# A change to a kernel

A Trainium2 kernel in raw Bass. Each change is traced through the code before it is run; then its result is given, and at the end why.

## The inputs

The reference program's inputs, by name, type and shape:

~~~text
x: float32 [16, 64, 256]
ctx_2048: float32 [16, 64, 256]
mask_BxS2_bk0: bool [16, 64]
g_xattn: float32 [2]
g_ffn: float32 [2]
L0_xattn_w: float32 [256]
L0_xattn_u: float32 [256]
L0_ffn_w_gate_up: float32 [2048, 256]
L0_ffn_w_proj: float32 [256, 1024]
L1_ffn_weight: float32 [256, 256]
L1_ffn_weight_scale: float32 []
L1_ffn_bias: float32 [256]
~~~

## The kernel

This version passes the check below. Parts that the changes do not touch are left out, as marked.

~~~python
from contextlib import ExitStack
import concourse.bass as bass
from concourse import mybir
from concourse.alu_op_type import AluOpType as ALU
ACT = mybir.ActivationFunctionType
AX_X = mybir.AxisListType.X
F32 = mybir.dt.float32
BF16 = mybir.dt.bfloat16
FP16 = mybir.dt.float16
U16 = mybir.dt.uint16
U32 = mybir.dt.uint32
U8 = mybir.dt.uint8
P = 128
LN_EPS = 1e-5
# ... lines 15 to 21 stand in the diff
FP8_MAX = 448.0
FP8_SCALE_MIN = 1e-7
# ... lines 24 to 26 left out
def gated_blocks(nc, x, ctx_in, mask, g_xattn, g_ffn, w_decay, u_bonus, w_gate_up, w_proj,
                 w_lin, w_lin_scale, b_lin, out):
    B, T, C = x.shape
    H = w_proj.shape[1]
    NTOK = B * T
    TILES = NTOK // P
    CHUNKS = 2
    TPC = TILES // CHUNKS
    CT = TPC * P
    BPC = B // CHUNKS
    CH = C // P
    HT = H // P
    RG = 4
    PAIRS = 6
    UNITS = 2 * TILES
# ... lines 42 to 51 stand in the diff
    assert (C, T, H, CT) == (256, 64, 1024, 512)
    with ExitStack() as ctx:
        def sb(name, shape, dt=F32):
            return ctx.enter_context(nc.sbuf_tensor(name, shape, dt))
        def sem(name):
            return ctx.enter_context(nc.semaphore(name))
        ps = ctx.enter_context(nc.psum_tensor("ps", [P, 8, 512], F32))
        xs = sb("xs", [P, TILES, C])
        ctx_sb = sb("ctx_sb", [P, TILES, C])
        xn = sb("xn", [P, TILES, C])
        ctxT = sb("ctxT", [P, CH, NTOK])
        wgu_raw = sb("wgu_raw", [P, RG, 4, C])
        wp_raw = sb("wp_raw", [P, 2, H])
        wlin_raw = sb("wlin_raw", [P, 2, C])
        wT = sb("wT", [P, PAIRS, 1024], BF16)
        wabs = sb("wabs", [P, PAIRS, 1024], BF16)
        wscale = sb("wscale", [P, PAIRS, 1024], BF16)
        wmask = sb("wmask", [P, 2, 1024], BF16)
# ... lines 70 to 81 stand in the diff
        minus_half = sb("minus_half", [P, TPC])
        t_row = sb("t_row", [GUARD_ROWS, CT], BF16)
        ngrow = sb("ngrow", [1, C])
        ngres = sb("ngres", [1, C])
        ngres2 = sb("ngres2", [1, C], BF16)
        ngparts = sb("ngparts", [GUARD_ROWS, C], BF16)
# ... lines 88 to 92 left out
        tg = sb("tg", [P, 4])
        dec = sb("dec", [P, CH, BPC * (T + 1)])
        kv = sb("kv", [P, CHUNKS * CH, 2, BPC, T + 1])
# ... lines 96 to 100 left out
        ve = sb("ve", [P, 4, TILES])
        rstd = sb("rstd", [P, 4, TILES])
        nmean = sb("nmean", [P, TILES])
        shift = sb("shift", [P, TILES])
        xhi = sb("xhi", [P, CHUNKS, CH, CT], FP16)
        xlo = sb("xlo", [P, CHUNKS, CH, CT], FP16)
        gmax_all = sb("gmax_all", [P, 2])
# ... lines 108 to 118 left out
        neg_ident = sb("neg_ident", [P, P], FP16)
# ... lines 120 to 129 left out
        E = sb("E", [P, TILES, P])
# ... lines 131 to 147 left out
        ET = wp_raw[:, 0, :]
# ... lines 149 to 152 left out
        xq = wabs[:, 0:2, :]
# ... lines 154 to 158 left out
        in_wlin = sem("in_wlin")
        in_wu = sem("in_wu")
# ... lines 161 to 167 stand in the diff
        xleft_ps = sem("xleft_ps")
        in_gates = sem("in_gates")
# ... lines 170 to 175 left out
        spread_0 = sem("spread_0")
# ... lines 177 to 184 left out
        GV_ready = sem("GV_ready")
# ... lines 186 to 188 left out
        G_ready = sem("G_ready")
# ... lines 190 to 195 left out
        yT_ready = sem("yT_ready")
        res_ready = [sem(f"res_ready{i}") for i in range(4)]
        mv_ready = [sem(f"mv_ready{i}") for i in range(4)]
        ve_ready = sem("ve_ready")
        rstd_ready = [sem(f"rstd_ready{i}") for i in range(4)]
        xn_ready = [sem(f"xn_ready{i}") for i in range(4)]
        xn_ready_act = sem("xn_ready_act")
# ... lines 203 to 206 left out
        wT_ready = sem("wT_ready")
        wabs_ready = sem("wabs_ready")
        wsum_ps = sem("wsum_ps")
        wsc_ready = sem("wsc_ready")
        wmag_ready = sem("wmag_ready")
        wq_ready = sem("wq_ready")
        gmax_done = sem("gmax_done")
# ... lines 214 to 216 left out
        xnT_ps = sem("xnT_ps")
        xhi_ready = sem("xhi_ready")
        xlo_ready = sem("xlo_ready")
# ... lines 220 to 228 left out
        neg_ready = sem("neg_ready")
# ... lines 230 to 269 left out
        def unit(n):
            if n < 2 * TPC:
                return n % TPC, n // TPC
            return n // 2, n % 2
        def proj_at(i):
# ... lines 275 to 280 stand in the diff
        def by_half(a):
            return a.rearrange("p (c t) -> p c t", c=CH)
# ... lines 283 to 290 left out
        def _(sp):
            for n, (t0, t1) in enumerate(X_PIECES):
                sp.dma_start(xs[:, t0:t1, :], x_t[:, t0:t1, :]).then_inc(in_x[n], 16)
                if n == 1:
                    sp.dma_start(ctx_sb[:, 0:TPC, :], ctx_t[:, 0:TPC, :]).then_inc(in_ctx[0], 16)
            for g in ROW_GROUPS[:2]:
                sp.dma_start(wgu_raw[:, g, :, :], wgu_t[g]).then_inc(in_wgu[g], 16)
            sp.dma_start(ctx_sb[:, TPC:TILES, :], ctx_t[:, TPC:TILES, :]).then_inc(in_ctx[1], 16)
# ... lines 299 to 310 left out
        def _(pool):
            own = [0]
            def link(ins):
                own[0] += 1
                ins.then_inc(own_p, 1)
                pool.wait_ge(own_p, own[0])
            pool.memset(ident[:, :], 0.0).then_inc(ident_0, 1)
            pool.wait_ge(ident_0, 1)
            pool.affine_select(out=ident[:, :], in_=ident[:, :], compare_op=ALU.not_equal, fill=1.0, base=0,
                               pattern=[[-1, P]], channel_multiplier=1).then_inc(ident_ready, 1)
            pool.memset(minus_half[:, :], -0.5)
            pool.iota(t_row[:, :], pattern=[[0, BPC], [1, T]], base=0, channel_multiplier=0,
                      allow_small_or_imprecise_dtypes=True).then_inc(const_ready, 1)
            pool.memset(kv.rearrange("p k w b t -> p (k w b) t")[:, :, 0:1], 0.0).then_inc(edges_ready, 1)
# ... lines 325 to 338 stand in the diff
                link(pool.tensor_scalar(ve[:, stage, tiles], mv[:, stage, tiles, 1], LN_EPS, 1.0, ALU.add, ALU.mult))
                pool.tensor_tensor(rstd[:, stage, tiles], ve[:, stage, tiles], minus_half[:, 0:n],
# ... lines 341 to 356 stand in the diff
            pool.tensor_scalar(bias_g[:, :], bias_bc[:, :], tg[:, 3:4], 0.0, ALU.mult, ALU.add).then_inc(bias_ready, 1)
            def weight_part(n):
                if n == 0:
                    pool.wait_ge(wl_f, 1)
                    ins = pool.tensor_scalar(wl_parts[:, 0, :, :], wl[:, :, :], 1.0, 0.0, ALU.mult, ALU.add)
                elif n == 1:
                    ins = pool.tensor_tensor(wl_res[:, 0, :, :], wl[:, :, :], wl_parts[:, 0, :, :], ALU.subtract)
                elif n == 2:
                    ins = pool.tensor_scalar(wl_parts[:, 1, :, :], wl_res[:, 0, :, :], 1.0, 0.0, ALU.mult, ALU.add)
                else:
                    ins = pool.tensor_tensor(wl_parts[:, 2, :, :], wl_res[:, 0, :, :], wl_parts[:, 1, :, :], ALU.subtract)
                ins.then_inc(wl_ready, 1)
            def mean_square(q):
                first, n = PARTS[q]
                tiles = slice(first, first + n)
                pool.wait_ge(sq_ready, 2 * (first + n))
                link(pool.tensor_tensor(msum[:, tiles], ssq[:, 0, tiles], ssq[:, 1, tiles], ALU.add))
                link(pool.tensor_scalar(msq[:, tiles], msum[:, tiles], 1.0 / H, rms_eps[:, 0:1], ALU.mult, ALU.add))
# ... lines 375 to 381 stand in the diff
                weight_part(n)
            mean_square(0)
            power(2, 0, 4, 2)
            mean_square(1)
            power(2, 4, 2, 3)
# ... lines 387 to 400 left out
        def _(act):
# ... lines 402 to 406 left out
            act.preload_act_table_set("exp_and_others")
            act.wait_ge(gates_ps, 1)
            act.activation(tg[:, :], ps[:, 6, 0:4], ACT.Tanh).then_inc(tg_ready, 1)
# ... lines 410 to 416 stand in the diff
                act.activation(dec[:, c, :], dec_ones[:, :], ACT.Copy, scale=decay[:, c:c + 1]).then_inc(dec_ready, 1)
            def front_values(h):
                for c in range(CH):
                    act.wait_ge(vT_ready, CH * h + c + 1)
                    act.activation(ctxT[:, c, h * CT:(h + 1) * CT], ps[:, 2 + c, :], ACT.Copy).then_inc(ctxT_ready, 1)
            def front_keys(h):
                if h == 0:
                    act.wait_ge(edges_ready, 1)
                for c in range(CH):
                    k = CH * h + c
                    kps = ps[:, c, :].rearrange("p (b t) -> p b t", t=T)
                    act.wait_ge(kT_ready, k + 1)
                    act.activation(kv[:, k, 0, :, 1:T + 1], kps, ACT.Exp).then_inc(G_ready, 1)
            def invert(k):
                act.wait_ge(den_ready, k + 1)
                act.activation(den[:, k, :], den[:, k, :], ACT.Ln).then_inc(ln_den, 1)
# ... lines 433 to 439 stand in the diff
                ins.then_inc(xn_ready_act, 1)
            def weights_in(p):
                act.wait_ge(wT_ps, p + 1)
                act.activation(wT[:, p, :], ps[:, 4 + 2 * (p % 2):6 + 2 * (p % 2), :].rearrange("p a b -> p (a b)"), ACT.Copy).then_inc(wT_ready, 1)
            def rest_in(n):
                p = QUANT_ORDER[n]
# ... lines 446 to 459 stand in the diff
            weights_in(1)
# ... lines 461 to 476 stand in the diff
                act.wait_ge(gate_ps, n + 1)
                if n >= 2:
# ... lines 479 to 484 left out
            def h_high(n):
                act.wait_ge(hT_ps, n + 1)
                act.activation(hhi[:, n % 2, :], ps[:, 3, :], ACT.Copy).then_inc(hhi_ready, 1)
            def h_low(n):
                act.wait_ge(left_ps, n + 1)
                act.activation(hlo[:, n % 2, :], ps[:, 3, :], ACT.Copy).then_inc(hlo_ready, 1)
# ... lines 491 to 495 left out
            def channels_in(out, q, ps_sem, done):
                first, n = PARTS[q]
                for k, bank in enumerate(SPACE[q]):
# ... lines 499 to 501 left out
                    act.activation(out[:, :, t0:t0 + m * P],
                                   ps[:, bank, 0:CH * m * P].rearrange("p (c t) -> p c t", c=CH), ACT.Copy).then_inc(done, 1)
# ... lines 504 to 510 left out
            def attn_in(q):
                first, n = PARTS[q]
                act.wait_ge(ET_ps, q + 1)
                act.activation(ET[:, first * P:(first + n) * P], ps[:, SPACE[q][-1], 0:n * P], ACT.Copy).then_inc(ET_ready, 1)
            for n in range(UNITS):
# ... lines 516 to 528 left out
                if n == 5:
                    act.preload_act_table_set("natural_log_exp_and_others")
                    invert(2)
# ... lines 532 to 540 stand in the diff
            h_high(UNITS - 1)
            h_low(UNITS - 1)
            act.preload_act_table_set("natural_log_exp_and_others")
# ... lines 544 to 548 left out
            channels_in(qT, 3, qT_ps, qT_ready)
            attn_in(1)
# ... lines 551 to 557 stand in the diff
            channels_in(xn3T, 2, xn3T_ps, xn3T_ready)
            channels_in(xn3T, 3, xn3T_ps, xn3T_ready)
            act.wait_ge(xn3T_ready, 5)
            act.wait_ge(finv_ready, 1)
            def over_scale(out, k, done):
                act.activation(out, xn3T[:, :, 2 * k * P:2 * (k + 1) * P], ACT.Copy,
# ... lines 564 to 568 left out
            for k in range(4):
                act.wait_ge(lin_ps, k + 1)
                act.activation(res[:, 2 * k:2 * k + 2, :].rearrange("p i c -> p (i c)"), ps[:, LAST_BANK[k], :], ACT.Copy).then_inc(fin_ready, 1)
        @block.tensor
        def _(pe):
# ... lines 574 to 582 left out
            def front_keys(h):
                pe.wait_ge(xn_ready[0], h + 1)
# ... lines 585 to 587 left out
                for c in range(CH):
                    if h > 0:
                        pe.wait_ge(G_ready, CH * (h - 1) + c + 1)
# ... lines 591 to 593 left out
                    mm = pe.matmul(ps[:, c, :], ngparts[0:GUARD_ROWS, c * P:(c + 1) * P], t_row[0:GUARD_ROWS, :],
                                   start=False, stop=True, skip_group_check=True)
                    mm.then_inc(kT_ready, 1)
            def weight_transposes(p):
# ... lines 598 to 604 left out
                bank = 4 + 2 * (p % 2)
                for a in range(2):
                    for i in range(4):
# ... lines 608 to 612 left out
                        t = pe.transpose(ps[:, bank + a, i * P:(i + 1) * P], src, ident[:, :])
                t.then_inc(wT_ps, 1)
            def weight_sums(p):
# ... lines 616 to 629 stand in the diff
                if n == 0:
                    pe.wait_ge(wT_ready, PAIRS)
                    pe.wait_ge(spread_ready, 1)
# ... lines 633 to 653 stand in the diff
                pe.wait_ge(amax_ready, 1)
                pe.transpose(ps[:, 7, 0:P], amax1[:, :].broadcast_to([P, P]), ident[:, :]).then_inc(aspread_ps, 1)
            def y_back(h):
                pe.wait_ge(y_ready, CH * (h + 1))
                if h == 0:
                    pe.wait_ge(ctxT_ready, CHUNKS * CH)
                else:
                    pe.wait_ge(rest_ready, PAIRS)
                    pe.wait_ge(wl_f, 1)
                for i in range(TPC):
                    for c in range(CH):
                        o = (i % 2) * C + c * P
# ... lines 666 to 685 stand in the diff
                    pe.wait_ge(xn_ready[2], q + 1)
                elif q == 0:
                    pe.wait_ge(xn_ready_act, 3)
                else:
                    pe.wait_ge(xn_ready[3], q)
                m = min(2, n)
                for k, bank in enumerate(SPACE[q]):
                    for c in range(CH):
                        for i in range(m):
                            o = (c * m + i) * P
                            t = pe.transpose(ps[:, bank, o:o + P], xn[:, first + 2 * k + i, c * P:(c + 1) * P], ident[:, :])
                    t.then_inc(ready, 1)
            def products(n, up):
                i, f = unit(n)
                h, o = i // TPC, (i % TPC) * P
                bank = 1 + n % 2 if up else 0
                for c in range(CH):
                    w = wT[:, 2 * f + up, c * 512:(c + 1) * 512]
                    pe.matmul(ps[:, bank, :], xhi[:, h, c, o:o + P], w, start=(c == 0), stop=False)
                    mm = pe.matmul(ps[:, bank, :], xlo[:, h, c, o:o + P], w, start=False, stop=(c == CH - 1))
                return mm
# ... lines 707 to 718 stand in the diff
            def up(n):
                if n == 0:
                    pe.wait_ge(wq_ready, WQ_UP[0])
                if n == TPC:
# ... lines 723 to 734 left out
            def h_left(n):
                pe.wait_ge(hhi_ready, n + 1)
                pe.matmul(ps[:, 3, :], neg_ident[:, :], hhi[:, n % 2, :], start=False, stop=True,
                          skip_group_check=True).then_inc(left_ps, 1)
            def project(n):
                i, f = unit(n)
                if n == 0:
                    pe.wait_ge(gmax_done, 1)
                    pe.wait_ge(wT_ready, PAIRS)
# ... lines 744 to 746 left out
                if n == 8:
                    pe.wait_ge(res_ready[2], 1)
                if n == 12:
                    pe.wait_ge(res_ready[2], 2)
# ... lines 751 to 753 left out
                for j in range(4):
                    for part, first in ((hhi, True), (hlo, False)):
                        mm = pe.matmul(proj_at(i), part[:, n % 2, j * P:(j + 1) * P],
# ... lines 757 to 759 left out
                if f == 1:
                    mm.then_inc(proj_ps, 1)
            def scores(q):
                first, n = PARTS[q]
                pe.wait_ge(qT_ready, sum(len(SPACE[r]) for r in range(q + 1)))
                for i in range(n):
                    for s in range(2):
                        r = (first + i) * P + 64 * s
                        for c in range(CH):
                            mm = pe.matmul(ps[64 * s:64 * s + 64, SPACE[q][0], i * T:(i + 1) * T],
                                           qT[:, c, r:r + 64], ctxT[:, c, r:r + 64],
                                           start=(c == 0), stop=(c == CH - 1))
                mm.then_inc(sc_ps, 1)
# ... lines 773 to 779 left out
            def attend(q):
                first, n = PARTS[q]
                pe.wait_ge(ET_ready, q + 1)
                for i in range(n):
                    mm = pe.matmul(part_tile(q, i), ET[:, (first + i) * P:(first + i + 1) * P],
                                   ctx_sb[:, first + i, :], start=True, stop=True)
                mm.then_inc(att_ps, 1)
            def linear_weight():
                pe.wait_ge(in_wlin, 16)
                pe.wait_ge(rest_ready, PAIRS)
# ... lines 790 to 794 left out
            def residual_back(k):
                pe.wait_ge(res_ready[3], (1, 1, 2, 4)[k])
# ... lines 797 to 803 left out
                for i in range(2):
                    pe.matmul(ps[:, LAST_BANK[k], i * C:(i + 1) * C], ident[:, :], bias_g[:, :], start=(i == 0), stop=False,
                              skip_group_check=True)
                for i in range(2):
                    pe.matmul(ps[:, LAST_BANK[k], i * C:(i + 1) * C], ident[:, :], res[:, 2 * k + i, :], start=False, stop=False,
                              skip_group_check=True)
            def keep_warm(n, bank, data):
# ... lines 811 to 817 stand in the diff
                t = pe.transpose(ps[:, 5, 2 * c:2 * c + 2], wu_row[0:2, c * P:(c + 1) * P], ident[0:2, 0:2])
            t.then_inc(wu_ps, 1)
            pe.wait_ge(in_gates, 48)
# ... lines 821 to 826 stand in the diff
            pe.wait_ge(tg_ready, 2)
            weight_transposes(0)
            weight_transposes(1)
            front_values(1)
# ... lines 831 to 844 stand in the diff
            keep_warm(WARM_FFN, 0, wabs)
            for n in range(UNITS + 2):
# ... lines 847 to 861 left out
                if n == 4:
                    linear_weight()
# ... lines 864 to 870 stand in the diff
                    scores(0)
                if n == 16:
# ... lines 873 to 898 left out
            for k in range(4):
                pe.wait_ge(xq_ready[k == 3], 1 if k == 3 else k + 1)
                for i in range(2):
                    n = 2 * k + i
                    for c in range(CH):
                        for part in range(3):
                            mm = pe.matmul(ps[:, LAST_BANK[k], i * C:(i + 1) * C], xq[:, c, n * P:(n + 1) * P],
                                           wl_parts[:, part, c, :], start=False, stop=(c == CH - 1 and part == 2),
                                           skip_group_check=True)
                mm.then_inc(lin_ps, 1)
        @block.vector
        def _(dve):
            own = [0]
            def step(ins):
                own[0] += 1
                ins.then_inc(own_v, 1)
                return own[0]
            def after(count):
                dve.wait_ge(own_v, count)
            def ln_stats(stage, first, n):
                last = None
                for i in range(first, first + n):
                    if stage == 0 and (i, i + 2) in X_PIECES:
                        dve.wait_ge(in_x[i // 2], 16)
                    now = step(dve.bn_stats(stats[:, i, :], res[:, i, :]))
                    if i > first:
                        after(last)
                        step(dve.bn_aggr(mv[:, stage, i - 1, :], stats[:, i - 1, :]))
                    last = now
                after(last)
                dve.bn_aggr(mv[:, stage, first + n - 1, :], stats[:, first + n - 1, :]).then_inc(mv_ready[stage], 1)
            def ln_apply(stage, first, n, count):
                dve.wait_ge(mv_ready[stage], count)
                dve.wait_ge(rstd_ready[stage], count)
                for i in range(first, first + n):
# ... lines 934 to 948 stand in the diff
                scan.then_inc(scan_ready, 1)
            def wkv_bonus(k):
                c = k % CH
                dve.wait_ge(scan_ready, k + 1)
                for w in range(2):
                    ins = dve.scalar_tensor_tensor(out=ratio[:, w, k, :].rearrange("p (b t) -> p b t", t=T),
                                                   in0=kv[:, k, w, :, 1:T + 1], scalar=gain[:, c:c + 1],
# ... lines 956 to 962 stand in the diff
                dve.wait_ge(inv_ready, k + 1)
                dve.tensor_tensor(y[:, k, :], y[:, k, :], den[:, k, :], ALU.mult).then_inc(y_ready, 1)
            def residual(stage, first, n, src, coef, count):
                for i in range(n):
                    ins = dve.scalar_tensor_tensor(out=res[:, first + i, :], in0=src(i),
                                                   scalar=coef(first + i), in1=res[:, first + i, :],
# ... lines 969 to 990 stand in the diff
                dve.wait_ge(wmag_ready, n + 1)
                dve.scalar_tensor_tensor(out=wT[:, p, :].bitcast(U32), in0=wT[:, p, :].bitcast(U32), scalar=sign_bits[:, 0:1],
                                         in1=wmask[:, b, :].bitcast(U32), op0=ALU.bitwise_and,
                                         op1=ALU.bitwise_or).then_inc(wq_ready, 1)
            def quant_here_0(p):
                n = QUANT_ORDER.index(p)
                b = n % 2
                dve.wait_ge(rest_ready, n + 1)
                if n >= 2:
                    dve.wait_ge(wq_ready, n - 1)
                dve.tensor_tensor(wsign[:, b, :], wscale[:, p, :], wabs[:, p, :], ALU.is_lt).then_inc(own_mask, 1)
                dve.tensor_tensor(wmask[:, b, :], wabs[:, p, :], wscale[:, p, :], ALU.add).then_inc(own_mask, 1)
            def quant_here_1(p):
                n = QUANT_ORDER.index(p)
                b = n % 2
                dve.wait_ge(own_mask, 2 * n + 2)
                dve.tensor_tensor(wmask[:, b, :], wmask[:, b, :], wsign[:, b, :], ALU.mult).then_inc(wmag_ready, 1)
            def quant_here(p):
                quant_here_0(p)
                quant_here_1(p)
            def ffn_mul(n):
# ... lines 1012 to 1017 left out
                dve.scalar_tensor_tensor(out=hbuf[:, b, :], in0=ps[:, 1 + b, :], scalar=pscale[:, 0:1],
                                         in1=sil[:, b, :], op0=ALU.mult, op1=ALU.mult).then_inc(h_ready, 1)
# ... lines 1020 to 1023 left out
            def softmax_in(q):
                first, n = PARTS[q]
                tiles = slice(first, first + n)
                dve.wait_ge(sc_ps, q + 1)
                dve.scalar_tensor_tensor(out=sc[:, tiles, :].rearrange("p i m -> p (i m)"), in0=ps[:, SPACE[q][0], 0:n * T],
                                         scalar=float(C) ** -0.5,
                                         in1=mask_add[:, tiles, :].rearrange("p i m -> p (i m)"),
                                         op0=ALU.mult, op1=ALU.add).then_inc(sc_read, 1)
# ... lines 1032 to 1036 left out
            def softmax_out(q):
                first, n = PARTS[q]
                tiles = slice(first, first + n)
# ... lines 1040 to 1044 left out
            def attn_out(q):
                first, n = PARTS[q]
                dve.wait_ge(att_ps, q + 1)
                residual(3, first, n, lambda j: part_tile(q, j), lambda i: scoef[:, i:i + 1], q + 1)
            def part_stats(stage, q):
                ln_stats(stage, *PARTS[q])
            def part_apply(stage, q):
                ln_apply(stage, *PARTS[q], q + 1)
            def greatest(q):
                first, n = PARTS[q]
                if q == 0:
                    dve.wait_ge(xn_ready_act, 3)
                else:
                    dve.wait_ge(xn_ready[3], q)
                return step(dve.tensor_reduce(amax[:, q:q + 1], xn[:, first:first + n, :].rearrange("p i c -> p (i c)"),
                                              AX_X, ALU.max, apply_absolute_value=True))
            dve.memset(sign_bits[:, :], 0x80008000)
            dve.memset(ngparts[:, :], 0.0).then_inc(guard_rows, 1)
            dve.memset(group_sum[:, :, :], 0.0).then_inc(group_0, 1)
# ... lines 1064 to 1081 stand in the diff
                after(step(dve.reciprocal(prod[:, :], pexp[:, :])))
                after(step(dve.tensor_scalar(pscale[:, :], prod[:, :], 0.25, None, ALU.mult)))
                dve.tensor_scalar(rms_eps[:, :], pscale[:, :], pscale[:, 0:1], RMS_EPS, ALU.mult, ALU.mult)
            ln_stats(0, 0, TPC)
# ... lines 1086 to 1091 left out
            dve.tensor_scalar(ngrow[:, :], wu_row[0:1, :], -1.0, 0.0, ALU.mult, ALU.min).then_inc(guard_rows, 1)
# ... lines 1093 to 1107 left out
            ln_stats(0, TPC, TPC)
            ln_apply(0, 0, TPC, 1)
            ln_apply(0, TPC, TPC, 2)
            wkv(0)
# ... lines 1112 to 1149 stand in the diff
                    quant_sign(5)
                if n == 5:
# ... lines 1152 to 1161 stand in the diff
                    ffn_out(0, 2, 0, 1)
                    ln_stats(2, 0, 2)
                if n == 10:
                    ffn_out(2, 2, 0, 2)
                    ln_stats(2, 2, 2)
# ... lines 1167 to 1202 left out
            dve.tensor_reduce(amax1[:, :], amax[:, :], AX_X, ALU.max).then_inc(amax_ready, 1)
            dve.wait_ge(aspread_ps, 1)
            dve.tensor_reduce(amax_all[:, :], ps[:, 7, 0:P], AX_X, ALU.max).then_inc(amax_done, 1)
# ... lines 1206 to 1260 left out
~~~

## The check

Each version is built for the chip and then run in the instruction-level simulator with its race detector on. The run must end, and the outputs must be finite and agree with the reference within bounds. A version can fail by a data race, a semaphore race, a deadlock, NaN or inf, wrong values, a read of memory that it has not written, or a refusal by the build. The simulator fills memory that was never written with NaN and refuses most reads of bytes that still belong to an earlier tile.

## Change 1, to the kernel above

~~~diff
--- before.py
+++ after.py
@@ -15,7 +15,7 @@
 RMS_EPS = 2.0 ** -23
 GROUP = 64
 SCALE_MIN = 1e-8
-WARM_UP = 32
+WARM_UP = 10
 WARM_FFN = 8
 WARM_LAST = 10
 BONUS_CAP = 60.0
@@ -42,10 +42,15 @@
     PARTS = [(0, 4), (4, 2), (6, 1), (7, 1)]
     SPACE = [(6, 7), (4,), (5,), (0,)]
     LAST_BANK = [1, 2, 3, 6]
+    X_PARTS = [(0, 2), (2, 2), (4, 2), (6, 2)]
     XN_BANKS = [(2, 3), (6, 7)]
     GU_PAIRS = 4
     QUANT_ORDER = [0, 1, 4, 2, 3, 5]
-    SCALE_ROWS = 16
+    SCALE_ROWS = 24
+    SCALE_ROW = [0, 8, 4, 12, 16, 20]
+    BLOCKS = SCALE_ROWS // 2
+    WARM_FRONT = 10
+    WARM_ROWS = 16
     GUARD_ROWS = 65
     X_PIECES = [(0, 2), (2, 4), (4, 8)]
     WQ_GATE, WQ_UP, WQ_PROJ = [1, 4], [2, 5], [3, 6]
@@ -70,12 +75,11 @@
         wsign = sb("wsign", [P, 2, 1024], BF16)
         ident = sb("ident", [P, P])
         sign_bits = sb("sign_bits", [P, 1], U32)
-        group_sum = sb("group_sum", [P, 8, SCALE_ROWS], BF16)
-        group_spread = sb("group_spread", [SCALE_ROWS, 8, P], BF16)
+        group_sum = sb("group_sum", [P, BLOCKS, SCALE_ROWS], BF16)
+        group_spread = sb("group_spread", [SCALE_ROWS, BLOCKS, P], BF16)
         neg_bf = sb("neg_bf", [P, P], BF16)
-        scales = sb("scales", [SCALE_ROWS, 2, 512], BF16)
-        scale_max = sb("scale_max", [8, 2])
-        scale_tops = sb("scale_tops", [P, 8])
+        scales = sb("scales", [SCALE_ROWS, 512], BF16)
+        scale_max = sb("scale_max", [16, 1])
         wu_row = sb("wu_row", [2, C])
         gate_row = sb("gate_row", [1, 5])
         dec_ones = sb("dec_ones", [P, BPC * (T + 1)])
@@ -161,7 +165,7 @@
         wu_ps = sem("wu_ps")
         gates_ps = sem("gates_ps")
         scale_max_ready = sem("scale_max_ready")
-        tops_ready = sem("tops_ready")
+        shift_ready = sem("shift_ready")
         spread_ready = sem("spread_ready")
         rest_ps = sem("rest_ps")
         rest_ready = sem("rest_ready")
@@ -275,6 +279,8 @@
             bank = (4, 4, 5, 5, 4, 4, 5, 0)[i]
             o = 0 if i >= 6 else (i % 2) * C
             return ps[:, bank, o:o + C]
+        def xn_bank(k):
+            return ps[:, XN_BANKS[k // 2][k % 2], :].rearrange("p (c t) -> p c t", c=CH)
         def part_tile(q, j):
             o = (j % 2) * C
             return ps[:, SPACE[q][j // 2], o:o + C]
@@ -325,14 +331,21 @@
             pool.memset(dec_ones[:, :], 1.0).then_inc(dec_0, 1)
             pool.wait_ge(dec_0, 1)
             pool.memset(dec_ones.rearrange("p (b t) -> p b t", t=T + 1)[:, :, 0:1], 0.0).then_inc(dec_0, 1)
+            pool.memset(group_spread[:, :, :], 0.0).then_inc(spread_0, 1)
+            pool.wait_ge(spread_0, 1)
+            spread = group_spread.rearrange("m k (s c) -> m k s c", s=2)
+            pool.affine_select(out=spread, in_=spread, compare_op=ALU.not_equal, fill=1.0, base=0,
+                               pattern=[[-2, BLOCKS], [-1, 2], [0, 64]], channel_multiplier=1).then_inc(spread_ready, 1)
             def power_and_shift(stage, first, n, count):
                 tiles = slice(first, first + n)
                 pool.wait_ge(mv_ready[stage], count)
                 link(pool.tensor_scalar(ve[:, stage, tiles], mv[:, stage, tiles, 1], LN_EPS, 1.0, ALU.add, ALU.mult))
-                link(pool.tensor_tensor(rstd[:, stage, tiles], ve[:, stage, tiles], minus_half[:, 0:n], ALU.pow))
+                pool.tensor_tensor(rstd[:, stage, tiles], ve[:, stage, tiles], minus_half[:, 0:n],
+                                   ALU.pow).then_inc(rstd_ready[stage], 1)
                 link(pool.tensor_scalar(nmean[:, tiles], mv[:, stage, tiles, 0], -1.0, 0.0, ALU.mult, ALU.add))
+                pool.wait_ge(rstd_ready[stage], count)
                 pool.tensor_tensor(shift[:, tiles], nmean[:, tiles], rstd[:, stage, tiles],
-                                   ALU.mult).then_inc(rstd_ready[stage], 1)
+                                   ALU.mult).then_inc(shift_ready, 1)
             def power(stage, first, n, count):
                 tiles = slice(first, first + n)
                 pool.wait_ge(mv_ready[stage], count)
@@ -341,16 +354,11 @@
                                    ALU.pow).then_inc(rstd_ready[stage], 1)
             power(0, 0, TPC, 1)
             power(0, TPC, TPC, 2)
-            pool.memset(group_spread[:, :, :], 0.0).then_inc(spread_0, 1)
-            pool.wait_ge(spread_0, 1)
-            spread = group_spread.rearrange("m k (s c) -> m k s c", s=2)
-            pool.affine_select(out=spread, in_=spread, compare_op=ALU.not_equal, fill=1.0, base=0,
-                               pattern=[[-2, 8], [-1, 2], [0, 64]], channel_multiplier=1).then_inc(spread_ready, 1)
-            pool.memset(E[:, :, :], 0.0)
+            power_and_shift(1, 0, TPC, 1)
             pool.wait_ge(in_mask, 32)
             link(pool.tensor_scalar(mask_f[:, :, :], mask_u8[:, :, :], 1.0, 0.0, ALU.mult, ALU.add))
             pool.tensor_scalar(mask_add[:, :, :], mask_f[:, :, :], -1.0, MASKED, ALU.add, ALU.mult).then_inc(const_ready, 1)
-            power_and_shift(1, 0, TPC, 1)
+            pool.memset(E[:, :, :], 0.0)
             pool.wait_ge(tg_ready, 2)
             pool.tensor_tensor(wls_tg[:, :], wls[:, :], tg[:, 3:4], ALU.mult).then_inc(wls_ready, 1)
             pool.wait_ge(in_bias, 16)
@@ -375,7 +383,8 @@
                 link(pool.tensor_tensor(rinv[:, tiles], msq[:, tiles], minus_half[:, 0:n], ALU.pow))
                 pool.tensor_scalar(rcoef[:, tiles], rinv[:, tiles], tg[:, 2:3], 0.0, ALU.mult,
                                    ALU.add).then_inc(rms_ready, 1)
-            power_and_shift(1, TPC, TPC, 2)
+            power(1, 4, 2, 2)
+            power(1, 6, 2, 3)
             for n in range(4):
                 if n > 0:
                     pool.wait_ge(wl_ready, n)
@@ -410,7 +419,6 @@
             act.activation(wls[:, :], ps[:, 6, 4:5], ACT.Copy).then_inc(tg_ready, 1)
             act.wait_ge(cols_ready, 2)
             act.activation(exp_out[:, :], exp_in[:, :], ACT.Exp).then_inc(decay_exp, 1)
-            act.preload_act_table_set("natural_log_exp_and_others")
             act.wait_ge(dec_0, 2)
             act.wait_ge(decay_exp, 1)
             for c in range(CH):
@@ -433,7 +441,7 @@
                 act.wait_ge(ln_den, k + 1)
                 act.activation(den[:, k, :], den[:, k, :], ACT.Exp, scale=-1.0).then_inc(inv_ready, 1)
             def ln_apply(stage, first, n, count):
-                act.wait_ge(rstd_ready[stage], count)
+                act.wait_ge(shift_ready, count)
                 for i in range(first, first + n):
                     ins = act.activation(xn[:, i, :], res[:, i, :], ACT.Identity, scale=rstd[:, stage, i:i + 1],
                                          bias=shift[:, i:i + 1])
@@ -446,14 +454,14 @@
                 act.wait_ge(rest_ps, n + 1)
                 act.activation(wscale[:, p, :].rearrange("p (a b) -> p a b", a=2), ps[:, 6:8, :],
                                ACT.Copy).then_inc(rest_ready, 1)
-            def xn_high(h):
-                for c in range(CH):
-                    act.wait_ge(xnT_ps, CH * h + c + 1)
-                    act.activation(xhi[:, h, c, :], ps[:, XN_BANKS[h][c], :], ACT.Copy).then_inc(xhi_ready, 1)
-            def xn_low(h):
-                for c in range(CH):
-                    act.wait_ge(xleft_ps, CH * h + c + 1)
-                    act.activation(xlo[:, h, c, :], ps[:, XN_BANKS[h][c], :], ACT.Copy).then_inc(xlo_ready, 1)
+            def xn_high(k):
+                h, o = X_PARTS[k][0] // TPC, (X_PARTS[k][0] % TPC) * P
+                act.wait_ge(xnT_ps, k + 1)
+                act.activation(xhi[:, h, :, o:o + 2 * P], xn_bank(k), ACT.Copy).then_inc(xhi_ready, 1)
+            def xn_low(k):
+                h, o = X_PARTS[k][0] // TPC, (X_PARTS[k][0] % TPC) * P
+                act.wait_ge(xleft_ps, k + 1)
+                act.activation(xlo[:, h, :, o:o + 2 * P], xn_bank(k), ACT.Copy).then_inc(xlo_ready, 1)
             front_values(0)
             front_keys(0)
             weights_in(0)
@@ -461,16 +469,19 @@
             front_values(1)
             front_keys(1)
             weights_in(2)
+            act.preload_act_table_set("natural_log_exp_and_others")
             invert(0)
             weights_in(3)
             weights_in(4)
+            weights_in(5)
             invert(1)
-            weights_in(5)
             rest_in(0)
             rest_in(1)
             ln_apply(1, 0, TPC // 2, 1)
             xn_high(0)
+            xn_high(1)
             xn_low(0)
+            xn_low(1)
             rest_in(2)
             act.preload_act_table_set("silu_and_others")
             def silu(n):
@@ -532,9 +543,11 @@
                     invert(3)
                     act.preload_act_table_set("silu_and_others")
                 if n == 7:
-                    ln_apply(1, TPC, TPC // 2, 2)
-                    xn_high(1)
-                    xn_low(1)
+                    xn_high(2)
+                    xn_low(2)
+                if n == 8:
+                    xn_high(3)
+                    xn_low(3)
                 if n == 13:
                     channels_in(qT, 0, qT_ps, qT_ready)
             square(UNITS - 1)
@@ -551,7 +564,7 @@
             softmax_exp(2)
             attn_in(2)
             softmax_exp(3)
-            ln_apply(3, 0, 4, 1)
+            ln_apply(3, 0, 4, 2)
             attn_in(3)
             channels_in(xn3T, 0, xn3T_ps, xn3T_ready)
             channels_in(xn3T, 1, xn3T_ps, xn3T_ready)
@@ -616,14 +629,11 @@
                 if p == 0:
                     pe.wait_ge(wT_ready, PAIRS)
                     pe.wait_ge(group_ready, 2)
-                if p == 2:
-                    pe.wait_ge(rest_ready, 2)
                 pe.wait_ge(wabs_ready, p + 1)
-                rows = 8 if p < 2 else SCALE_ROWS
                 for a in range(2):
-                    k = 2 * (p % 2 if p < 2 else p - 2) + a
-                    mm = pe.matmul(ps[0:rows, 6, :], group_sum[:, k, 0:rows], wabs[:, p, a * 512:(a + 1) * 512],
-                                   start=(k == 0), stop=(2 * k + 2 == rows), skip_group_check=True)
+                    mm = pe.matmul(ps[0:SCALE_ROWS, 6, :], group_sum[:, SCALE_ROW[p] // 2 + a, :],
+                                   wabs[:, p, a * 512:(a + 1) * 512], start=(p == 0 and a == 0),
+                                   stop=(p == PAIRS - 1 and a == 1), skip_group_check=True)
                 mm.then_inc(wsum_ps, 1)
             def weight_rest(n):
                 p = QUANT_ORDER[n]
@@ -633,21 +643,17 @@
                     pe.wait_ge(neg_ready, 2)
                 else:
                     pe.wait_ge(rest_ready, n)
-                pe.wait_ge(wsc_ready, 1 if p < 2 else 2)
+                pe.wait_ge(wsc_ready, 1)
                 pe.wait_ge(wabs_ready, p + 1)
-                rows = 8 if p < 2 else SCALE_ROWS
                 for a in range(2):
-                    k = 2 * (p if p < 2 else p - 2) + a
                     bank = 6 + a
-                    pe.matmul(ps[:, bank, :], group_spread[0:rows, k, :], scales[0:rows, int(p >= 2), :],
+                    pe.matmul(ps[:, bank, :], group_spread[:, SCALE_ROW[p] // 2 + a, :], scales[:, :],
                               start=True, stop=False)
                     mm = pe.matmul(ps[:, bank, :], neg_bf[:, :], wabs[:, p, a * 512:(a + 1) * 512], start=False, stop=True)
                 mm.then_inc(rest_ps, 1)
             def spread_scales():
-                pe.wait_ge(wsc_ready, 2)
                 pe.wait_ge(scale_max_ready, 1)
-                for n in range(2):
-                    t = pe.transpose(ps[:, 4, 8 * n:8 * n + 8], scale_max[0:8, n:n + 1].broadcast_to([8, P]), ident[0:8, 0:8])
+                t = pe.transpose(ps[:, 4, 0:16], scale_max[:, :].broadcast_to([16, P]), ident[0:16, 0:16])
                 t.then_inc(gspread_ps, 1)
             def spread_greatest():
                 pe.wait_ge(xn3T_ready, 2)
@@ -666,20 +672,26 @@
                         t = pe.transpose(ps[:, XN_BANKS[h][i // 2], o:o + P], y[:, CH * h + c, i * P:(i + 1) * P], ident[:, :])
                     if i % 2:
                         t.then_inc(yT_ready, 1)
-            def ffn_in(h):
-                pe.wait_ge(res_ready[1], h + 1)
-                pe.wait_ge(xn_ready_act, h + 1)
-                pe.wait_ge(xn_ready[1], h + 1)
+            def ffn_in(k):
+                first, n = X_PARTS[k]
+                bank = XN_BANKS[k // 2][k % 2]
+                pe.wait_ge(res_ready[1], (1, 1, 2, 3)[k])
+                if k == 0:
+                    pe.wait_ge(xn_ready_act, 1)
+                else:
+                    pe.wait_ge(xn_ready[1], k)
                 for c in range(CH):
-                    for i in range(TPC):
-                        t = pe.matmul(ps[:, XN_BANKS[h][c], i * P:(i + 1) * P],
-                                      xn[:, h * TPC + i, c * P:(c + 1) * P], ident[:, :],
-                                      start=(i == 0), stop=False, is_transpose=True, skip_group_check=True)
-                    t.then_inc(xnT_ps, 1)
-                for c in range(CH):
-                    pe.wait_ge(xhi_ready, CH * h + c + 1)
-                    pe.matmul(ps[:, XN_BANKS[h][c], :], neg_ident[:, :], xhi[:, h, c, :], start=False, stop=True,
-                              skip_group_check=True).then_inc(xleft_ps, 1)
+                    for i in range(n):
+                        o = (c * n + i) * P
+                        t = pe.matmul(ps[:, bank, o:o + P], xn[:, first + i, c * P:(c + 1) * P], ident[:, :],
+                                      start=(c == 0 and i == 0), stop=False, is_transpose=True, skip_group_check=True)
+                t.then_inc(xnT_ps, 1)
+            def ffn_in_left(k):
+                first, n = X_PARTS[k]
+                h, o = first // TPC, (first % TPC) * P
+                pe.wait_ge(xhi_ready, k + 1)
+                pe.matmul(xn_bank(k), neg_ident[:, :], xhi[:, h, :, o:o + n * P], start=False, stop=True,
+                          skip_group_check=True).then_inc(xleft_ps, 1)
             def channel_major(stage, q, ready):
                 first, n = PARTS[q]
                 if stage == 2:
@@ -707,12 +719,14 @@
             def gate(n):
                 if n == 0:
                     pe.wait_ge(G_ready, CHUNKS * CH)
-                    pe.wait_ge(xlo_ready, CH)
+                    pe.wait_ge(xlo_ready, 2)
                     pe.wait_ge(wq_ready, WQ_GATE[0])
                 if n == TPC:
                     pe.wait_ge(wq_ready, WQ_GATE[1])
                 if n == 2 * TPC:
-                    pe.wait_ge(xlo_ready, 2 * CH)
+                    pe.wait_ge(xlo_ready, 3)
+                if n == 3 * TPC:
+                    pe.wait_ge(xlo_ready, 4)
                 if n >= 1:
                     pe.wait_ge(sil_ready, n)
                 products(n, 0).then_inc(gate_ps, 1)
@@ -811,7 +825,7 @@
                 for _ in range(n):
                     pe.matmul(ps[:, bank, :], neg_bf[:, :], data[:, 0, 0:512], start=True, stop=True)
             pe.wait_ge(ident_ready, 1)
-            for _ in range(WARM_UP):
+            for _ in range(WARM_ROWS):
                 pe.transpose(ps[:, 7, 0:P], ident[:, :], ident[:, :])
             pe.wait_ge(in_wu, 32)
             for c in range(CH):
@@ -821,6 +835,8 @@
             for j in range(5):
                 t = pe.transpose(ps[:, 6, j:j + 1], gate_row[0:1, j:j + 1].broadcast_to([1, P]), ident[0:1, 0:1])
             t.then_inc(gates_ps, 1)
+            for _ in range(WARM_UP):
+                pe.transpose(ps[:, 7, 0:P], ident[:, :], ident[:, :])
             front_values(0)
             front_keys(0)
             pe.wait_ge(cols_ready, 2)
@@ -831,14 +847,21 @@
             front_keys(1)
             for p in range(2, PAIRS):
                 weight_transposes(p)
-            weight_sums(0)
-            weight_sums(1)
+            pe.wait_ge(neg_ready, 2)
+            pe.wait_ge(G_ready, CHUNKS * CH)
+            keep_warm(WARM_FRONT, 0, wabs)
+            for p in range(3):
+                weight_sums(p)
             y_back(0)
+            for p in range(3, PAIRS):
+                weight_sums(p)
             weight_rest(0)
             weight_rest(1)
-            for p in range(2, PAIRS):
-                weight_sums(p)
+            keep_warm(WARM_FRONT, 0, wabs)
             ffn_in(0)
+            ffn_in(1)
+            ffn_in_left(0)
+            ffn_in_left(1)
             weight_rest(2)
             spread_scales()
             pe.wait_ge(G_ready, CHUNKS * CH)
@@ -864,7 +887,11 @@
                 if n == 6:
                     y_back(1)
                 if n == 7:
-                    ffn_in(1)
+                    ffn_in(2)
+                    ffn_in_left(2)
+                if n == 8:
+                    ffn_in(3)
+                    ffn_in_left(3)
                 if n == 12:
                     channel_major(2, 0, qT_ps)
                 if n == 14:
@@ -934,15 +961,17 @@
                     ins = dve.tensor_scalar(xn[:, i, :], res[:, i, :], mv[:, stage, i, 0:1], rstd[:, stage, i:i + 1],
                                             ALU.subtract, ALU.mult)
                 ins.then_inc(xn_ready[stage], 1)
-            def wkv_sums(k):
+            def wkv_product(k):
                 h, c = k // CH, k % CH
                 v = ctxT[:, c, h * CT:(h + 1) * CT].rearrange("p (b t) -> p b t", t=T)
                 dve.wait_ge(ctxT_ready, k + 1)
                 dve.wait_ge(G_ready, k + 1)
-                gv = step(dve.tensor_tensor(kv[:, k, 1, :, 1:T + 1], kv[:, k, 0, :, 1:T + 1], v, ALU.mult))
+                dve.tensor_tensor(kv[:, k, 1, :, 1:T + 1], kv[:, k, 0, :, 1:T + 1], v, ALU.mult).then_inc(GV_ready, 1)
+            def wkv_scan(k):
+                c = k % CH
                 if k < CH:
                     dve.wait_ge(dec_ready, c + 1)
-                after(gv)
+                dve.wait_ge(GV_ready, k + 1)
                 for w in range(2):
                     scan = dve.tensor_tensor_scan(sums[:, k, w, :, :].rearrange("p b t -> p (b t)"), dec[:, c, :],
                                                   kv[:, k, w, :, :].rearrange("p b t -> p (b t)"), 0.0, ALU.mult, ALU.add)
@@ -956,7 +985,8 @@
                                                    in1=sums[:, k, w, :, 0:T], op0=ALU.mult, op1=ALU.add)
                     ins.then_inc(den_ready if w == 0 else Rv_ready, 1)
             def wkv(k):
-                wkv_sums(k)
+                wkv_product(k)
+                wkv_scan(k)
                 wkv_bonus(k)
             def wkv_out(k):
                 dve.wait_ge(Rv_ready, k + 1)
@@ -969,22 +999,24 @@
                                                    op0=ALU.mult, op1=ALU.add)
                 ins.then_inc(res_ready[stage], 1)
                 dve.wait_ge(res_ready[stage], count)
-            def mix_out(h):
+            def mix_out():
                 dve.wait_ge(tg_ready, 1)
-                dve.wait_ge(yT_ready, 2 * h + 2)
-                residual(1, h * TPC, TPC, lambda i: ps[:, XN_BANKS[h][i // 2], (i % 2) * C:(i % 2 + 1) * C], lambda i: tg[:, 0:1], h + 1)
+                dve.wait_ge(yT_ready, 2)
+                residual(1, 0, TPC, lambda i: ps[:, XN_BANKS[0][i // 2], (i % 2) * C:(i % 2 + 1) * C], lambda i: tg[:, 0:1], 1)
+            def mix_pair(k):
+                dve.wait_ge(yT_ready, k + 1)
+                residual(1, 2 * k, 2, lambda i: ps[:, XN_BANKS[1][k - 2], i * C:(i + 1) * C], lambda i: tg[:, 0:1], k)
             def weights_abs(p):
                 dve.wait_ge(wT_ready, p + 1)
                 dve.tensor_scalar(wabs[:, p, :].bitcast(U16), wT[:, p, :].bitcast(U16), 0x7FFF, None,
                                   ALU.bitwise_and).then_inc(wabs_ready, 1)
-            def weights_scale(stage):
-                rows = (8, SCALE_ROWS)[stage]
-                dve.wait_ge(wsum_ps, (2, PAIRS)[stage])
-                dve.tensor_scalar(scales[0:rows, stage, :], ps[0:rows, 6, :], 1.0 / GROUP, SCALE_MIN,
+            def weights_scale():
+                dve.wait_ge(wsum_ps, PAIRS)
+                dve.tensor_scalar(scales[:, :], ps[0:SCALE_ROWS, 6, :], 1.0 / GROUP, SCALE_MIN,
                                   ALU.mult, ALU.max).then_inc(wsc_ready, 1)
             def greatest_scales():
-                dve.wait_ge(wsc_ready, 2)
-                dve.tensor_reduce(scale_max[:, :], scales[0:8, :, :], AX_X, ALU.max).then_inc(scale_max_ready, 1)
+                dve.wait_ge(wsc_ready, 1)
+                dve.tensor_reduce(scale_max[:, :], scales[0:16, :], AX_X, ALU.max).then_inc(scale_max_ready, 1)
             def quant_sign(p):
                 n = QUANT_ORDER.index(p)
                 b = n % 2
@@ -1064,18 +1096,16 @@
             dve.wait_ge(group_0, 1)
             diagonal = group_sum.rearrange("p k m -> p (k m)")
             for s in range(2):
-                dve.memset(diagonal[64 * s:64 * s + 64, s:s + 7 * (SCALE_ROWS + 2) + 1:SCALE_ROWS + 2],
+                dve.memset(diagonal[64 * s:64 * s + 64, s:s + (BLOCKS - 1) * (SCALE_ROWS + 2) + 1:SCALE_ROWS + 2],
                            1.0).then_inc(group_ready, 1)
             dve.wait_ge(ident_ready, 1)
             dve.tensor_scalar(neg_ident[:, :], ident[:, :], -1.0, None, ALU.mult).then_inc(neg_ready, 1)
             dve.tensor_scalar(neg_bf[:, :], ident[:, :], -1.0, None, ALU.mult).then_inc(neg_ready, 1)
             def power_of_two():
                 dve.wait_ge(gspread_ps, 1)
-                dve.tensor_copy(scale_tops[:, :], ps[:, 4, 0:8]).then_inc(tops_ready, 1)
-                dve.wait_ge(tops_ready, 1)
-                dve.tensor_tensor(scale_tops[:, :], scale_tops[:, :], ps[:, 4, 8:16], ALU.max).then_inc(gmax_done, 1)
+                dve.tensor_reduce(gmax_all[:, :], ps[:, 4, 0:16].rearrange("p (g n) -> p g n", g=2), AX_X,
+                                  ALU.max).then_inc(gmax_done, 1)
                 dve.wait_ge(gmax_done, 1)
-                after(step(dve.tensor_reduce(gmax_all[:, :], scale_tops.rearrange("p (g n) -> p g n", g=2), AX_X, ALU.max)))
                 after(step(dve.tensor_tensor(prod[:, :], gmax_all[:, 0:1], gmax_all[:, 1:2], ALU.mult)))
                 after(step(dve.tensor_scalar(pexp[:, :].bitcast(mybir.dt.uint32), prod[:, :].bitcast(mybir.dt.uint32),
                                              0x7F800000, None, ALU.bitwise_and)))
@@ -1112,38 +1142,39 @@
             weights_abs(0)
             wkv(1)
             weights_abs(1)
+            weights_abs(2)
             wkv_out(0)
-            weights_abs(2)
+            weights_abs(3)
+            weights_abs(4)
             wkv_out(1)
-            for p in range(3, PAIRS):
-                weights_abs(p)
-            weights_scale(0)
-            mix_out(0)
+            weights_abs(5)
+            wkv_product(2)
+            mix_out()
             ln_stats(1, 0, TPC)
-            quant_here_0(0)
+            weights_scale()
+            greatest_scales()
             ln_apply(1, TPC // 2, TPC // 2, 1)
-            quant_here_1(0)
+            quant_here(0)
             quant_sign(0)
-            weights_scale(1)
-            greatest_scales()
             quant_here(1)
             quant_sign(1)
             power_of_two()
-            quant_here(4)
-            quant_sign(4)
+            wkv_scan(2)
             for n in range(UNITS):
                 ffn_mul(n)
                 if n == 0:
+                    quant_here(4)
+                    quant_sign(4)
+                if n == 1:
                     quant_here(2)
                     quant_sign(2)
-                if n == 1:
+                if n == 2:
                     quant_here(3)
                     quant_sign(3)
-                if n == 2:
-                    wkv_sums(2)
+                    wkv_bonus(2)
                 if n == 3:
-                    wkv_bonus(2)
-                    wkv_sums(3)
+                    wkv_product(3)
+                    wkv_scan(3)
                 if n == 4:
                     wkv_bonus(3)
                     quant_here(5)
@@ -1152,10 +1183,13 @@
                     wkv_out(2)
                     wkv_out(3)
                 if n == 6:
-                    mix_out(1)
-                    ln_stats(1, TPC, TPC)
+                    mix_pair(2)
+                    ln_stats(1, 4, 2)
+                    mix_pair(3)
+                    ln_stats(1, 6, 2)
                 if n == 7:
-                    ln_apply(1, TPC + TPC // 2, TPC // 2, 2)
+                    ln_apply(1, 4, 2, 2)
+                    ln_apply(1, 6, 2, 3)
                     dve.wait_ge(const_ready, 2)
                     dve.tensor_reduce(valid[:, :], mask_f[:, :, :], AX_X, ALU.max)
                 if n == 8:
~~~

### Trace

1. The diff, in order.
   - Constants: WARM_UP 10, X_PARTS, SCALE_ROWS 24, SCALE_ROW, BLOCKS 12, WARM_FRONT 10, WARM_ROWS 16.
   - Buffers: `group_sum`, `group_spread`, `scales` and `scale_max` are reshaped, and `scale_tops` goes. `tops_ready` becomes `shift_ready`. `xn_bank` is added.
   - Pool: the spread block moves up, `power_and_shift` signals in two places, the `E` memset moves, and stage 1 tiles 4..7 use `power` twice.
   - ACT: `ln_apply` waits on `shift_ready`; `xn_high` and `xn_low` go by pair; table loads and `weights_in(5)` move; the call `ln_apply(1, TPC, TPC // 2, 2)` is removed; the stage 3 count becomes 2.
   - PE: weight sums form one group of 24 rows; `spread_scales`, `ffn_in`, `ffn_in_left` and the gate waits change; warm transposes on bank 7 and two `keep_warm(WARM_FRONT, 0, wabs)` are added; the order changes.
   - DVE: wkv is split, `mix_out` and `mix_pair` replace the old form, there is one `weights_scale`, `power_of_two` is shorter, and the schedule is new.

2. Scale rows. Does each block of `group_sum` put its two groups in its own rows? The flat diagonal starts at s and steps 26 for 12 entries, so block k has ones at row 2k+s. The last index is s + 286, at most 287 of 288. SCALE_ROW gives p0 rows 0-3, p2 4-7, p1 8-11, p3 12-15, p4 16-19 and p5 20-23. The affine pattern `[[-2, BLOCKS], [-1, 2], [0, 64]]` fills where m = 2k+s, which matches. The maximum over rows 0-15, split g=2, gives max(p0,p2) and max(p1,p3), the same grouping as the old elementwise maximum. Values agree.

3. The accumulation in bank 6. Only p=0, a=0 has `start`. All later sums write the same 24 rows and 512 columns and accumulate. Between p=2 and p=3, `y_back(0)` writes banks 2 and 3 only, so no `first_mm` lands in bank 6. The Trainium skill's PSUM page makes the clear bank-wide, and only on the bank written. `pe.wait_ge(wT_ready, PAIRS)` holds until ACT has read the transposes from banks 6 and 7. This closes.

4. Pool handshake. `rstd_ready[1]` goes 1 (from the pow in `power_and_shift`), 2, 3. `pool.wait_ge(rstd_ready[stage], count)` stands before the shift product, so `shift_ready` = 1 covers both operands for ACT. DVE `ln_apply(1, 4, 2, 2)` and `(1, 6, 2, 3)` match `mv_ready[1]` 2 and 3. This closes.

5. FFN inputs. `ffn_in(k)` waits for `res_ready[1]` 1, 1, 2, 3. The residual calls give 1 (tiles 0-3), 2 (4,5) and 3 (6,7), each after the bank was read. `xn_ready[1]` is 1 from tiles 2,3, then 2 and 3, and the waits are k = 1, 2, 3. Part 0 uses `xn_ready_act` 1 for tiles 0,1. In the gates, n=8 is tile 4 and waits for `xlo_ready` 3; n=12 is tile 6 and waits for 4. `yT_ready` reaches 3 and 4 for `mix_pair(2)` and `(3)`. All close.

6. The first warm block on PE:
   `pe.wait_ge(neg_ready, 2)`
   `pe.wait_ge(G_ready, CHUNKS * CH)`
   `keep_warm(WARM_FRONT, 0, wabs)`.
   Its body has no wait: `pe.matmul(ps[:, bank, :], neg_bf[:, :], data[:, 0, 0:512], ...)`. Bank 0 is free, because `G_ready` 4 means that ACT has read all keys. `neg_bf` is covered by `neg_ready` 2. Who writes `wabs[:, 0, 0:512]`? DVE's `weights_abs(0)`, with `.then_inc(wabs_ready, 1)`. The PE wait `pe.wait_ge(wabs_ready, p + 1)` stands inside `weight_sums`, which comes after this block.

7. Can another chain order that write before the read? `G_ready` 4 comes from ACT `front_keys(1)`, which needs `kT_ready` 4 and so `xn_ready[0]` 2. DVE signals that in `ln_apply(0, TPC, TPC, 2)`, before `wkv(0)` and `weights_abs(0)`. `neg_ready` is earlier still.
   The waits at the head of `weight_transposes` are left out. Suppose that, for bank reuse, pair 5 waits on ACT's `weights_in(3)`. ACT runs `invert(0)` before it, which needs `den_ready` 1 from `wkv_bonus(0)`. DVE issues `weights_abs(0)` after that bonus, so even this chain stops short of it. No printed line puts the write before the read. The read may find new bytes on a favourable schedule, but nothing orders the pair, and a read of unwritten bytes is possible on an unfavourable one.

8. The second `keep_warm(WARM_FRONT, 0, wabs)` follows `weight_sums`, where `wabs_ready` reached 6. The WARM_UP transposes write bank 7 from `ident` while ACT reads bank 6: different banks, so no collision. Both close.

9. The removed ACT call. ACT's `ln_apply` ends with `ins.then_inc(xn_ready_act, 1)`, once per call. Before, the calls were (1,0), (1,TPC) and (3,0), giving 1, 2, 3. Now they are (1,0) and (3,0), giving 1 and 2. The unchanged waits are `pe.wait_ge(xn_ready_act, 3)` in `channel_major` for stage 3, q == 0, and the same in `greatest(0)` on DVE. Could a left-out ACT call supply one more? The old code used 2 for the second half of stage 1 and 3 for stage 3, which leaves no room for another call before stage 3. After `ln_apply(3, 0, 4, 2)` ACT goes to `attn_in(3)` and `channels_in(xn3T, 0, ...)`, which needs PE's `xn3T_ps`, while PE stands at count 3. This is a wait that nothing can meet, near the end of the kernel.

10. Does anything stop the front sooner? `weights_in(5)` comes before `invert(1)` and depends only on transposes. DVE `weights_abs(5)` follows. `weights_scale` waits for `wsum_ps` 6, which needs PE's `y_back(0)` and all `wabs_ready`; DVE has already issued `wkv_out(0)`, `wkv_out(1)` and every `weights_abs`. `power_of_two` needs `gspread_ps`, after `weight_rest(2)`. That in turn needs ACT's `rest_in(1)` and `wabs`, neither behind it. No earlier hang appears.

11. Two faults stand. The unordered read of `wabs` by PE against DVE's `weights_abs(0)` comes in the front phase, far ahead of the final layer norm. The missing third increment of `xn_ready_act` would hang the kernel afterwards in any case. The race is met first, subject to the left-out waits in `weight_transposes`, so the forecast is a data race on `wabs`, with the deadlock behind it.

Verdict before the run: it fails with a data race (chance of passing: 2 in 100).

### Result

The version failed with a data race.

~~~text
RaceCondition: Single-core race (core 0)
READ(wabs) without proper synchronization with prior op WRITE(wabs) which is DVE instruction #47, but this READ is only synchronized with DVE instructions through #45.
Prior Instruction I-1527 : DVE TensorScalarPtr wait:S[wT_ready]>=1 out=[dt.uint16@wabs_set:[[6144, 128], [1, 1024]]] in=[dt.uint16@wT_set:[[6144, 128], [1, 1024]], 32767] op0=AluOpType.bitwise_and reverse0=False op1=AluOpType.bypass reverse1=False apply_transpose=False is_tensor_scalar_addr=False is_scalar_tensor_tensor=False is_tensor_tensor_scan=False negate_second_output=False  update:S[wabs_ready]++1
Current Instruction I-656 :  PE Matmult wait:S[G_ready]>=4 out=[dt.float32@ps_set:[[4096, 128], [1, 512]]] in=[dt.bfloat16@wabs_set:[[6144, 128], [1, 512]], dt.bfloat16@neg_bf_set:[[128, 128], [1, 128]]] start_tensor_calc=True stop_tensor_calc=True tile_size=(128, 128) tile_position=(0, 0) 
~~~

## Trying a fix

Steps 6 and 7 found it: the READ is the first `keep_warm`, DVE instruction #47 is `weights_abs(0)`, and `G_ready` covers DVE only through #45. PE needs `wabs_ready` 1 first. Step 9's lost increment needs both stage 3 `xn_ready_act` waits at 2.

~~~diff
--- before.py
+++ after.py
@@ -698,5 +698,5 @@
                     pe.wait_ge(xn_ready[2], q + 1)
                 elif q == 0:
-                    pe.wait_ge(xn_ready_act, 3)
+                    pe.wait_ge(xn_ready_act, 2)
                 else:
                     pe.wait_ge(xn_ready[3], q)
@@ -850,4 +850,5 @@
             pe.wait_ge(neg_ready, 2)
             pe.wait_ge(G_ready, CHUNKS * CH)
+            pe.wait_ge(wabs_ready, 1)
             keep_warm(WARM_FRONT, 0, wabs)
             for p in range(3):
@@ -1086,5 +1087,5 @@
                 first, n = PARTS[q]
                 if q == 0:
-                    dve.wait_ge(xn_ready_act, 3)
+                    dve.wait_ge(xn_ready_act, 2)
                 else:
                     dve.wait_ge(xn_ready[3], q)
~~~

`wabs_ready` 1 puts the write of pair 0 before the warm reads. It adds no circle, because `weight_sums(0)` needs the same count before any later PE work. The two remaining ACT `ln_apply` calls supply `xn_ready_act` 1 and 2, so 2 still means that stage 3 is written. The main risk is a left-out line that relies on an old count or on the moved `E` memset; a pass is the likelier outcome. Chance of passing: 77 in 100.

The patched version passed the check.

The pass confirms that the patch cures the race; it was not run on a chip. The two lowered `xn_ready_act` waits were not tested alone. "`G_ready` covers DVE only through #45" misreads the message, which counts all of PE's earlier waits: step 7 ends `G_ready` 4 before `wkv(0)`, so #45 likely came through `den_ready`. Given up: warm products before `weights_abs(0)` completes.

## Why change 1 failed

The rule comes from the message: a read needs a synchronisation that covers the prior write. Before the change, the front's first read of `wabs` was in `weight_sums`, behind its own wait.

Not run on a chip: this race should not alter the result. The warm product in bank 0 is never used, and `gate` overwrites all 512 columns with `start=(c == 0)`, which the Trainium skill's PSUM page describes as clearing the bits and overwriting.

The trace in hindsight. Step 7 decided it, and its supposed chain through `den_ready` 1 fits the message, though it rests on left-out lines. On a chip, a NaN from unwritten bytes would stay in discarded bank 0 output. Recounted: diagonal end 11 × 26 + 1 = 287 of 288; `xn_ready_act` ends at 2; `yT_ready` reaches 4. Step 9's hang is a second fault that no run shows; the patched version lowers both waits to 2. The pass supports steps 2 to 5, 8 and 10 for the simulator only.

To carry over. When filler matmuls that borrow a real buffer are added or moved earlier on the tensor queue, check that a wait, direct or through a chain, orders the earlier writes of the bytes they read before them, even though their output is discarded. When a call that increments a semaphore is removed, recount every later wait on it.
